# A change to a kernel

A Trainium2 kernel in raw Bass. Each change is traced through the code before it is run; then its result is given, and at the end why.

## The inputs

From the reference program:

~~~python
kernel_name = 'mk_recurrent_d1_jaxref_r8_216fce'
_drawn_inputs = setup_inputs
def setup_inputs(seed: int=0):
    np.random.seed(seed)
    _w = jnp.asarray
    def _L0_attn_setup():
        import jax, jax.numpy as jnp
        import numpy as np
        B, T, C, H = (2, 256, 256, 16)
        HD = C // H
        BASE = 10000.0
        def _rope_tables(seq_len, d):
            p = jnp.arange(d // 2, dtype=jnp.float32)
            theta = jnp.power(BASE, -2.0 ** p / d)
            pos = jnp.arange(1, seq_len + 1, dtype=jnp.float32)[:, None]
            c = pos * theta
            ang = jnp.concatenate([c, c], axis=-1)
            return (jnp.cos(ang), jnp.sin(ang))
        def _rope(x):
            d = x.shape[-1]
            cos, sin = _rope_tables(x.shape[-2], d)
            half = d // 2
            x_rot = jnp.concatenate([-x[..., half:], x[..., :half]], axis=-1)
            return x * cos + x_rot * sin
        key = jax.random.key(seed)
        k1, k2, k3 = jax.random.split(key, 3)
        x = jax.random.normal(k1, (B, T, C), dtype=jnp.float32)
        Wqkv = jax.random.normal(k2, (3 * C, C), dtype=jnp.float32) * 0.02
        bqkv = jnp.zeros((3 * C,), dtype=jnp.float32)
        Wo = jax.random.normal(k3, (C, C), dtype=jnp.float32) * 0.02
        bo = jnp.zeros((C,), dtype=jnp.float32)
        return {'x': x, 'Wqkv': Wqkv, 'bqkv': bqkv, 'Wo': Wo, 'bo': bo}
    _L0_attn_in = _L0_attn_setup()
    def _L0_ffn_setup():
        import math
        import jax, jax.numpy as jnp
        import numpy as np
        DIM = 256
        RANK = 8
        B, T = (4, 512)
        def _orthogonal(key, n):
            a = jax.random.normal(key, (n, n), dtype=jnp.float32)
            q, r = jnp.linalg.qr(a)
            q = q * jnp.sign(jnp.diagonal(r))[None, :]
            return q
        key = jax.random.key(seed)
        kx, kf = jax.random.split(key)
        x = jax.random.normal(kx, (B, T, DIM), dtype=jnp.float32)
        fkeys = jax.random.split(kf, RANK)
        factors = jnp.stack([_orthogonal(fkeys[r], DIM) * (r + 1) ** (-0.5) for r in range(RANK)])
        bias = jnp.zeros((DIM,), dtype=jnp.float32)
        return {'x': x, 'factors': factors, 'bias': bias}
    _L0_ffn_in = _L0_ffn_setup()
    _d = {'L0_attn_x': _L0_attn_in['x'], 'L0_attn_Wqkv': _L0_attn_in['Wqkv'], 'L0_attn_bqkv': _L0_attn_in['bqkv'], 'L0_attn_Wo': _L0_attn_in['Wo'], 'L0_attn_bo': _L0_attn_in['bo'], 'L0_ffn_factors': _L0_ffn_in['factors'], 'L0_ffn_bias': _L0_ffn_in['bias']}
    _x0 = _d['L0_attn_x']
    _d['L0_attn_x'] = jax.random.normal(jax.random.fold_in(jax.random.key(seed), 1), (4, 512, 256), dtype=_x0.dtype)
    del _x0
    return _d
def setup_inputs(seed=0):
    import zlib
    import numpy as np
    out = dict(_drawn_inputs(seed))
    spreads = {'L0_attn_bqkv': (0.0, 0.754), 'L0_attn_bo': (0.0, 0.397), 'L0_ffn_bias': (0.0, 0.8)}
    factors = {'L0_attn_Wqkv': 8.0, 'L0_attn_Wo': 4.974}
    for name, (base, spread) in spreads.items():
        noise = np.random.default_rng([zlib.crc32(name.encode()), seed]).standard_normal(out[name].shape)
        drawn = base * np.exp(spread * noise) if base else spread * noise
        out[name] = jnp.asarray(drawn.astype(out[name].dtype))
    for name, factor in factors.items():
        out[name] = (out[name] * factor).astype(out[name].dtype)
    return out
~~~

## The kernel

This version passes the check below. Parts that the changes do not touch are left out, as marked.

~~~python
from contextlib import ExitStack
import numpy as np
import concourse.bass as bass
from concourse import mybir
ALU = mybir.AluOpType
ACT = mybir.ActivationFunctionType
AX_X = mybir.AxisListType.X
F32 = mybir.dt.float32
F32R = mybir.dt.float32r
BF16 = mybir.dt.bfloat16
P = 128
B, T, C = 4, 512, 256
H, HD = 16, 16
HALF = HD // 2
RANK = 8
QT = T // P
KC = C // P
Q_PARTS = (0, 0, 1)
K_PARTS = (0, 1, 0)
PARTS = 2
SIDES = 2
ROWS = P // SIDES
SHIFT_ROWS = 2
DOT_ROWS = ROWS - SHIFT_ROWS
ROW_STEP = ROWS // HALF
GROUPS = H // 4
PAIRS = H // 2
UNITS = 2
UH = H // UNITS
UR = P // 2
UP = PAIRS // UNITS
UG = GROUPS // UNITS
PARITIES = 2
STACKED_PARTS = (Q_PARTS, K_PARTS)
PLACES = len(Q_PARTS) * 2
STACK_DMAS = 2 * PLACES
SPLITS = 4
EPS = 1e-5
MASKED = -1e30
LOWEST = -3e38
SPLIT_PRODUCTS = ((0, 0), (0, 1), (1, 0))
BANKS = 7
X_SLOTS = 3
PROB_SLOTS = 15
WARM_UP = 12
KEEP_WARM = 5
VECTOR_MASKS_FROM = 1
MAX_CHUNKS = 12
EXP_CHUNKS = 10
FILLS = 4
def side(head):
    return slice(head % SIDES * ROWS, head % SIDES * ROWS + ROWS)
def max_chunk(group, c):
    h = 4 * group
    if c < 4:
        return 3, [h + c]
    if c < 8:
        return 2, [h + c - 4]
    return (1 if c < 10 else 0), [h + c % 2, h + 2 + c % 2]
def max_column(b, head):
    pair, odd = divmod(head % UH, SIDES)
    if b == 0 and head < UH:
        return pair // 2 * 2 * SIDES + odd * 2 + pair % 2
    return odd * UP + pair
def exp_chunk(group, c):
    h = 4 * group + c % 2
    if c in (0, 1, 4, 5):
        return [(h + c // 4 * 2, 0, 0)]
    if c < 8:
        return [(h + c // 4 * 2, 1, 0), (h + c // 4 * 2, 3, 3 * P)]
    return [(h, 2, 0), (h + 2, 2, 2 * P)]
def prob_place(head, key_tile):
    for c in range(EXP_CHUNKS):
        for h, j, col in exp_chunk(head // 4, c):
            if (h, j) == (head, key_tile):
                return c, col
def masked_by_vector(b, heads):
    return len(heads) == 1 or b >= VECTOR_MASKS_FROM
SYNC, SCALAR, GPSIMD = range(3)
FIRST_QUEUES = ((SYNC, GPSIMD), (SYNC, SCALAR))
def first_dmas(queue):
    return sum(2 * STACKED_PARTS[n].count(part) for part in range(PARTS) for n in range(2)
               if FIRST_QUEUES[part][n] == queue)
def stack_rows(place):
    return slice(place, P - ROW_STEP + place + 1, ROW_STEP)
def shift_row(r):
    return slice(DOT_ROWS + r, ROWS + DOT_ROWS + r + 1, ROWS)
def in_pairs(steps, start, end):
    return [(start + (end - start) * (step[2] // 2 * 2 - steps[0][2]) / (steps[-1][2] + 1 - steps[0][2]), step)
            for step in steps]
def attention_steps(b, g):
    s = []
    before = b * GROUPS + g - 1
    gb, gg = before // GROUPS, before % GROUPS
    for c in range(EXP_CHUNKS):
        s.append((c, ("scores", b, g * EXP_CHUNKS + c)))
        if before >= 0:
            s += [(c, (kind, gb, gg)) for kind, at in VALUES_AT if at == c]
    return s
def spread(steps, start, end):
    return [(start + (end - start) * (c // 2 * 2) / EXP_CHUNKS, step) for c, step in steps]
def shift_pairs(kind, b, u):
    first = UP // 2 if (kind, b, u) == ("shift", 0, 0) else 0
    return slice(first, first + (UP // 2 if (b, u) == (0, 0) else UP))
CHAINS = (
# ... lines 106 to 140 left out
ATTENTION = ((1.223, 1.423), (1.436, 1.636), (1.931, 2.131), (2.131, 2.331), (2.331, 2.531), (2.531, 2.762),
             (3.616, 3.874), (3.883, 4.301), (4.301, 4.541), (5.132, 5.428), (5.688, 5.888), (6.660, 6.973),
             (6.979, 7.250), (7.253, 7.624), (7.624, 7.824), (7.824, 8.036))
MAXIMA = ((0.885, 1.016), (1.111, 1.231), (1.577, 1.698), (1.709, 1.829), (1.844, 1.964), (1.966, 2.198),
          (2.325, 2.537), (2.539, 2.742), (2.910, 3.121), (3.750, 4.033), (4.253, 4.616), (5.151, 5.392),
          (5.394, 5.810), (6.620, 6.757), (6.844, 6.964), (7.078, 7.376))
VALUES_AT = (("values", 2), ("take_o", 3), ("turn_o", 7))
# ... lines 148 to 161 left out
RING_KINDS = ("turn_x", "sum_factors", "project_qk", "project_vg", "maxima", "first_shift", "shift", "scores", "turn_o", "turn_y", "project_o",
              "end_turn_o", "end_turn_y")
def block_kernel(nc, x, wqk, bqk, wv, wo, factors, bias_rows, cos, sin, out):
    steps = plan()
    seen, nth, ring_order = {}, {}, []
    for step in steps:
        seen[step[0]] = seen.get(step[0], 0) + 1
# ... lines 169 to 175 left out
    ring_place = {step: n for n, step in enumerate(ring_order)}
    def count(kind, b, i=0):
        return nth[(kind, b, i)]
    def normalised(b):
        return QT * (count("normalise", b) - 1) + QT // 2
    with ExitStack() as ctx:
        def sb(name, shape, dt=F32):
            return ctx.enter_context(nc.sbuf_tensor(name, shape, dt))
        def bank(name):
            return ctx.enter_context(nc.psum_tensor(name, [P, 512], F32))
        def sem(name):
            return ctx.enter_context(nc.semaphore(name))
        ident = sb("ident", [P, P])
        ident_bf = sb("ident_bf", [P, P], BF16)
        later_k = sb("later_k", [P, T], BF16)
        cos_t = sb("cos_t", [P, T])
        sin_t = sb("sin_t", [P, T])
        wqk_sb = sb("wqk_sb", [P, 2, KC, 4 * P], F32R)
        bqk_sb = sb("bqk_sb", [P, 4])
        wvg_sb = sb("wvg_sb", [P, 2, KC, 2 * C], F32R)
        wo_sb = sb("wo_sb", [P, 2, KC, C], F32R)
# ... lines 197 to 209 left out
        qk = [[sb(f"stack_{n}{i}", [P, PAIRS, T], F32R) for n in "qk"] for i in range(2)]
        vaug = sb("vaug", [P, 2, QT, H, HD + 1])
        gate = sb("gate", [P, 2, QT, C])
        rowmax = sb("rowmax", [P, QT, UNITS, UH])
# ... lines 214 to 221 left out
        fac_end = KC * RANK * C
        fac = stage[:, 0:fac_end].rearrange("p (k r e) -> p k r e", k=KC, r=RANK)
        raw_qk = stage[:, fac_end:fac_end + KC * 4 * P].rearrange("p (k n) -> p k n", k=KC)
        raw_v, raw_o = (stage[:, a:a + KC * C].rearrange("p (k n) -> p k n", k=KC)
                        for a in (fac_end + KC * 4 * P, fac_end + KC * (4 * P + C)))
        o_ps = bank("o_ps")
        ring_ps = [bank(f"ring_ps{i}") for i in range(BANKS)]
        s_wqk = [sem(f"qk_weights_loaded{u}") for u in range(UNITS)]
        s_tables = sem("rotary_tables_loaded")
        s_wv = sem("v_weights_loaded")
        s_wo = sem("o_weights_loaded")
        s_first_x = [sem(f"first_x_loaded{i}") for i in range(2)]
        s_x = [sem(f"x_loaded{i}") for i in range(X_SLOTS)]
        s_consts = sem("constants_built")
        s_pool_own = sem("pool_own")
        s_dve_own = sem("dve_own")
        s_ones = sem("value_ones_set")
        s_rows = [[sem(f"stack_rows_set_{n}{i}") for n in "qk"] for i in range(PARITIES)]
        s_fac = [sem(f"factors_loaded{k}") for k in range(KC)]
        s_bias = sem("bias_loaded")
        s_split_high = sem("weights_high")
# ... lines 243 to 246 left out
        done_pe = {k: sem(f"pe_{k}") for k in RING_KINDS + ("values", "end_values")}
        taken = {k: sem(f"taken_{k}") for k in RING_KINDS + ("take_o", "end_values")}
# ... lines 249 to 271 left out
        out_v = out.rearrange("b (t p) c -> b p t c", p=P)
        def ring_bank(step):
            return ring_ps[ring_place[step] % BANKS]
        def wait_bank(pe, step):
            n = ring_place[step] - BANKS
            if n >= 0:
                before = ring_order[n]
                pe.wait_ge(taken[before[0]], nth[before])
        block = ctx.enter_context(nc.Block())
        def wait_stack(eng, b, u):
            others = 0
            if (b % PARITIES, u) == (0, 0):
                others = first_dmas(SCALAR) + first_dmas(GPSIMD)
                eng.wait_ge(s_first_stack[0], 16 * first_dmas(SCALAR))
                eng.wait_ge(s_first_stack[1], 16 * first_dmas(GPSIMD))
            eng.wait_ge(s_stack[b % PARITIES][u], 16 * (STACK_DMAS * (b // PARITIES + 1) - others))
        def rotary_signal(kind, b, u):
            return s_first_rotary[kind] if (b, u) == (0, 0) else s_rotary[kind]
        def wait_rotary(eng, kind, b, u):
            eng.wait_ge(rotary_signal(kind, b, u), 1 if (b, u) == (0, 0) else count(kind, b, u) - 1)
        def place(eng, b, u, n, part, placed=None):
            if part == 0:
# ... lines 294 to 296 left out
            if b < PARITIES and u == 0:
                eng.wait_ge(s_rows[b][n], FILLS)
            placed = placed or s_stack[b % PARITIES][u]
            for product, held in enumerate(STACKED_PARTS[n]):
                if held == part:
                    for half in range(2):
                        eng.dma_start(qk[b % PARITIES][n][stack_rows(2 * product + half), u * UP:(u + 1) * UP, :]
                                      .bitcast(F32), parts[n * UR:(n + 1) * UR, u, part, half, :].bitcast(F32)
                                      ).then_inc(placed, 16)
        def fill(eng, b, n, i):
            width = PAIRS // FILLS
            eng.memset(qk[b][n][:, i * width:(i + 1) * width, :].bitcast(F32), float(n)).then_inc(s_rows[b][n], 1)
        @block.sync
        def _(sp):
            for half in range(2):
                tiles = slice(half * QT // 2, (half + 1) * QT // 2)
                sp.dma_start(xbuf[:, 0, tiles], x_v[0, :, tiles]).then_inc(s_first_x[half], 16)
            sp.dma_start(cos_t[:], cos).then_inc(s_tables, 16)
            sp.dma_start(sin_t[:], sin).then_inc(s_tables, 16)
            sp.dma_start(bqk_sb[:], bqk).then_inc(s_tables, 16)
            for k in range(KC):
                sp.dma_start(fac[:, k], factors[:, k * P:(k + 1) * P, :].rearrange("r p e -> p r e")
                             ).then_inc(s_fac[k], 16)
            sp.dma_start(raw_v, wv.rearrange("(k p) n -> p k n", p=P)).then_inc(s_wv, 16)
            sp.dma_start(raw_o, wo.rearrange("(k p) n -> p k n", p=P)).then_inc(s_wo, 16)
            sp.dma_start(bias_sb[:], bias_rows).then_inc(s_bias, 16)
            for kind, b, i in steps:
                if kind == "load":
                    if i >= X_SLOTS:
                        sp.wait_ge(s_result, count("project_o", i - X_SLOTS, 1))
                    sp.dma_start(xbuf[:, i % X_SLOTS], x_v[i]).then_inc(s_x[i % X_SLOTS], 16)
                elif kind == "stack":
                    u, part = divmod(i, PARTS)
                    if b >= PARITIES and part == 0:
                        sp.wait_ge(done_pe["scores"], count("scores", b - PARITIES, (u + 1) * UG * EXP_CHUNKS - 1))
                    for n in range(2):
                        if (b, u) != (0, 0) or FIRST_QUEUES[part][n] == SYNC:
                            place(sp, b, u, n, part)
                elif kind == "store":
                    if b == B - 1:
                        sp.wait_ge(s_last_result, i + 1)
                    else:
                        sp.wait_ge(s_result, count("project_o", b, i))
                    sp.dma_start(out_v[b, :, 2 * i:2 * i + 2, :], result[:, i]).then_inc(s_out[i], 16)
            for i in range(2):
                sp.wait_ge(s_out[i], 16 * B)
        products = [(k, parts_of) for k in range(KC) for parts_of in SPLIT_PRODUCTS]
        def end_bank(half):
            return ring_bank(("end_values", B - 1, 1)) if half else o_ps
        def value_products(pe, ps, b, group, start, end):
            for j in range((end - 1) // P + 1):
                first = max(j * P, start)
                for s in range(4):
                    h = 4 * group + s
                    c, col = prob_place(h, j)
                    slot = ((b * GROUPS + group) * EXP_CHUNKS + c) % PROB_SLOTS
                    mm = pe.matmul(ps[32 * s:32 * s + HD + 1, first:end], vaug[:, b % 2, j, h, :],
                                   probs[:, slot, col + first - j * P:col + end - j * P],
                                   start=(j == 0), stop=((j + 1) * P >= end))
            return mm
        def output_products(pe, ps, i, some):
            for n, (k, (a, m)) in enumerate(some):
                for s in range(2):
                    t = 2 * i + s
                    mm = pe.matmul(ps[:, s * C:(s + 1) * C], yT[:, a, k, t * P:(t + 1) * P], wo_sb[:, m, k, :],
                                   start=(k == 0 and n == 0 and s == 0),
                                   stop=(k == KC - 1 and n == len(some) - 1 and s == 1))
            return mm
        @block.tensor
        def _(pe):
            pe.wait_ge(s_consts, 3)
            for _ in range(WARM_UP):
                pe.matmul(ring_ps[BANKS - 1][:, :], ident_bf[:], later_k[:], start=True, stop=True)
            for step in steps:
                kind, b, i = step
                if kind in RING_KINDS:
                    if step != ("project_o", B - 1, i) and (kind not in ("maxima", "scores") or i % 2 == 0):
                        wait_bank(pe, step)
                    ps = ring_bank(step)
                if kind == "turn_x":
                    for t in range(QT):
                        if b == 0 and t < QT // 2:
                            pe.wait_ge(s_first_xn, t + 1)
                        else:
                            pe.wait_ge(s_xn, normalised(b) - QT + t + 1)
                        mm = pe.transpose(ps[:, t * P:(t + 1) * P], xn[:, t, i * P:(i + 1) * P], ident[:])
                    mm.then_inc(done_pe[kind], 1)
                elif kind == "project_qk":
                    if b == 0 and i % 2 == 0:
                        pe.wait_ge(s_split, count("split", 0, i // 2))
                    pe.wait_ge(taken["turn_x"], count("turn_x", b, KC - 1))
                    for n, (k, (a, m)) in enumerate(products):
                        mm = pe.matmul(ps[:, :], wqk_sb[:, a, k, i * P:(i + 1) * P], xnT[:, m, k, :],
                                       start=(n == 0), stop=(n == len(products) - 1))
                    mm.then_inc(done_pe[kind], 1)
                elif kind == "keep_warm":
                    for _ in range(KEEP_WARM):
                        pe.matmul(ring_ps[BANKS - 1][:, :], ident_bf[:], later_k[:], start=True, stop=True)
                elif kind == "sum_factors":
                    for k in range(KC):
                        pe.wait_ge(s_fac[k], 16)
                        for r in range(RANK):
                            mm = pe.matmul(ps[:, k * C:(k + 1) * C], ident[:], fac[:, k, r, :],
                                           start=(k == 0 and r == 0), stop=(k == KC - 1 and r == RANK - 1))
                    mm.then_inc(done_pe[kind], 1)
                elif kind == "project_vg":
                    pe.wait_ge(taken["turn_x"], count("turn_x", b, KC - 1))
# ... lines 404 to 406 left out
                    for n, (k, (a, m)) in enumerate(products):
                        mm = pe.matmul(ps[:, :], xnT[:, a, k, i * P:(i + 1) * P], wvg_sb[:, m, k, :],
                                       start=(n == 0), stop=(n == len(products) - 1))
                    mm.then_inc(done_pe[kind], 1)
                elif kind == "maxima" and i % 2 == 0:
                    if i % (UG * MAX_CHUNKS) == 0:
                        unit = i // (UG * MAX_CHUNKS)
                        wait_stack(pe, b, unit)
                    wait_bank(pe, (kind, b, i + 1))
                    both = [(ring_bank((kind, b, n)), *max_chunk(n // MAX_CHUNKS, n % MAX_CHUNKS)) for n in (i, i + 1)]
                    count_heads = len(both[0][2])
                    for s in range(count_heads):
                        for ps, tile, heads in both:
                            h, width = heads[s], (tile + 1) * P
                            rows = slice(side(h).start, side(h).start + DOT_ROWS)
                            last = s == count_heads - 1 and masked_by_vector(b, heads)
                            mm = pe.matmul(ps[:, s * width:(s + 1) * width],
                                           qk[b % 2][0][rows, h // SIDES, tile * P:(tile + 1) * P],
                                           qk[b % 2][1][rows, h // SIDES, 0:width], start=(s == 0), stop=last)
                            if last:
                                mm.then_inc(done_pe[kind], 1)
                    for ps, tile, heads in both:
                        if not masked_by_vector(b, heads):
                            width = (tile + 1) * P
                            diagonal = ps[:, 0:len(heads) * width].rearrange("p (h k) -> p h k", k=width)[:, :, tile * P:]
                            later = later_k[:, T - P:].unsqueeze(1).broadcast_to([P, len(heads), P])
                            pe.matmul(diagonal, ident_bf[:], later, start=False, stop=True).then_inc(done_pe[kind], 1)
                elif kind in ("first_shift", "shift"):
                    pairs = shift_pairs(kind, b, i)
                    pe.wait_ge(taken["maxima"], count("maxima", b, (i * UG + pairs.stop // 2) * MAX_CHUNKS - 1))
                    for t in range(QT):
                        mm = pe.transpose(ps[0:SIDES * (pairs.stop - pairs.start), t * P:(t + 1) * P],
                                          rowmax[:, t, i, SIDES * pairs.start:SIDES * pairs.stop], ident[:])
                    mm.then_inc(done_pe[kind], 1)
                elif kind == "scores" and i % 2 == 0:
                    if b == 0 and i == 0:
                        pe.wait_ge(s_first_shift, 16 * SHIFT_ROWS)
                    if i % (UG * EXP_CHUNKS) == (EXP_CHUNKS if b == 0 and i < UG * EXP_CHUNKS else 0):
                        unit = i // (UG * EXP_CHUNKS)
                        pe.wait_ge(s_shift[b % PARITIES][unit], 16 * SHIFT_ROWS * (b // PARITIES + 1))
                    wait_bank(pe, (kind, b, i + 1))
                    both = [(ring_bank((kind, b, n)), exp_chunk(n // EXP_CHUNKS, n % EXP_CHUNKS)) for n in (i, i + 1)]
                    for n in range(len(both[0][1])):
                        for ps, blocks in both:
                            h, j, col = blocks[n]
                            pe.matmul(ps[:, col:col + T - j * P],
                                      qk[b % 2][1][side(h), h // SIDES, j * P:(j + 1) * P],
                                      qk[b % 2][0][side(h), h // SIDES, j * P:T], start=(n == 0), stop=False)
                    for ps, blocks in both:
                        if len(blocks) == 1:
                            diagonal = ps[:, 0:P]
                        else:
                            step_c = blocks[1][2] // P
                            diagonal = ps[:, :].rearrange("p (n q) -> p n q", q=P)[:, 0:step_c + 1:step_c, :]
                        own = ident_bf[:].unsqueeze(1).broadcast_to([P, len(blocks), P])
                        pe.matmul(diagonal, later_k[:, T - P:], own, start=False, stop=True
                                  ).then_inc(done_pe[kind], 1)
                elif kind == "values":
                    pe.wait_ge(taken["scores"], (b * GROUPS + i + 1) * EXP_CHUNKS)
                    n = count(kind, b, i)
                    if n > 1:
                        pe.wait_ge(taken["take_o"], n - 1)
                    if i == 0:
# ... lines 470 to 473 left out
                elif kind == "end_values":
                    if i == 0:
                        pe.wait_ge(taken["scores"], B * GROUPS * EXP_CHUNKS)
                        pe.wait_ge(taken["take_o"], B * GROUPS - 1)
                    else:
                        wait_bank(pe, step)
                    value_products(pe, end_bank(i), b, GROUPS - 1, i * T // 2, (i + 1) * T // 2
                                   ).then_inc(done_pe[kind], 1)
                elif kind == "end_turn_o":
                    pe.wait_ge(taken["end_values"], i + 1)
                    for t in range(i * QT // 2, (i + 1) * QT // 2):
                        mm = pe.transpose(ps[:, t * P:(t + 1) * P], oT[:, t * P:(t + 1) * P], ident[:])
                    mm.then_inc(done_pe[kind], 1)
                elif kind == "end_turn_y":
                    pe.wait_ge(taken["end_turn_o"], i + 1)
                    for t in range(i * QT // 2, (i + 1) * QT // 2):
                        mm = pe.transpose(ps[:, t * P:(t + 1) * P], y[:, t, C - P:], ident[:])
                    mm.then_inc(done_pe[kind], 1)
                elif kind == "turn_o":
                    pe.wait_ge(taken["take_o"], count("take_o", b, i))
                    for t in range(QT):
                        mm = pe.transpose(ps[:, t * P:(t + 1) * P], oT[:, t * P:(t + 1) * P], ident[:])
                    mm.then_inc(done_pe[kind], 1)
                elif kind == "turn_y":
                    pe.wait_ge(taken["turn_o"], count("turn_o", b, (i + 1) * GROUPS // KC - 1))
                    for t in range(QT):
                        mm = pe.transpose(ps[:, t * P:(t + 1) * P], y[:, t, i * P:(i + 1) * P], ident[:])
                    mm.then_inc(done_pe[kind], 1)
                elif kind == "begin_o":
                    wait_bank(pe, ("project_o", b, i))
# ... lines 504 to 519 left out
        def rotary_step(eng, kind, b, i):
            if kind == "rotate":
                eng.wait_ge(taken["project_qk"], count("project_qk", b, 2 * i + 1))
                eng.tensor_tensor(rotated[i][:, 0, :], rotated[i][:, 0, :], by_sin[:, 1, :], ALU.subtract)
                eng.tensor_tensor(rotated[i][:, 1, :], rotated[i][:, 1, :], by_sin[:, 0, :], ALU.add
                                  ).then_inc(rotary_signal(kind, b, i), 1)
            else:
                eng.wait_ge(s_high, count("high", b, i))
                eng.tensor_tensor(parts[:, i, 1], rotated[i], parts[:, i, 0].bitcast(F32), ALU.subtract
                                  ).then_inc(rotary_signal(kind, b, i), 1)
        @block.vector
        def _(dve):
            own = [0]
            def after(instruction):
                own[0] += 1
                instruction.then_inc(s_dve_own, 1)
                dve.wait_ge(s_dve_own, own[0])
            for i in range(FILLS):
                fill(dve, 0, 0, i)
            for step in steps:
# ... lines 540 to 564 left out
                if kind == "stats":
# ... lines 566 to 575 left out
                    if b > 0:
                        dve.wait_ge(s_xn, normalised(b - 1))
                    dve.tensor_scalar(rstd[:], moments[:, :, 1], EPS, None, ALU.add).then_inc(s_moments, 1)
                elif kind == "centre":
                    dve.wait_ge(s_pow, count("rstd", b))
                    dve.scalar_tensor_tensor(out=centre[:], in0=moments[:, :, 0], scalar=-1.0, in1=rstd[:],
                                             op0=ALU.mult, op1=ALU.mult).then_inc(s_rstd, 1)
                elif kind == "normalise" and b == 0:
                    dve.wait_ge(s_rstd, 1)
                    for t in range(QT // 2):
                        dve.tensor_scalar(xn[:, t, :], xbuf[:, 0, t, :], rstd[:, t:t + 1], centre[:, t:t + 1],
                                          ALU.mult, ALU.add).then_inc(s_first_xn, 1)
                elif kind == "split":
                    raw, split = weight_splits[i]
# ... lines 590 to 609 left out
                                             in1=cos_t[:], op0=ALU.add, op1=ALU.mult)
                    dve.scalar_tensor_tensor(out=by_sin[:, i % 2, :], in0=ps[:, :], scalar=bqk_sb[:, i:i + 1],
                                             in1=sin_t[:], op0=ALU.add, op1=ALU.mult
                                             ).then_inc(taken[kind], 1)
                elif kind in ("rotate", "low") and (b, i) == (0, 0):
                    rotary_step(dve, kind, b, i)
                elif kind == "maxima":
                    dve.wait_ge(done_pe[kind], count(kind, b, i))
                    if b == 0 and i == 0:
                        dve.wait_ge(s_consts, 3)
                    if b > 0 and i % (UG * MAX_CHUNKS) == 0:
                        unit = i // (UG * MAX_CHUNKS)
                        dve.wait_ge(done_pe["shift"], count("shift", b - 1, unit))
                    tile, heads = max_chunk(i // MAX_CHUNKS, i % MAX_CHUNKS)
                    width = (tile + 1) * P
                    unit, column = heads[0] // UH, max_column(b, heads[0])
                    if masked_by_vector(b, heads):
                        for s, h in enumerate(heads):
                            scores = ps[:, s * width:(s + 1) * width]
                            last = dve.tensor_tensor_reduce(scores, scores, later_k[:, T - width:], 1.0, LOWEST,
                                                            ALU.add, ALU.max,
                                                            rowmax[:, tile, unit, column + s:column + s + 1])
                    else:
                        last = dve.tensor_reduce(rowmax[:, tile, unit, column:column + len(heads)],
                                                 ps[:, 0:len(heads) * width].rearrange("p (h k) -> p h k", k=width),
                                                 AX_X, ALU.max)
                    last.then_inc(taken[kind], 1)
                elif kind in ("first_shift", "shift"):
                    pairs = shift_pairs(kind, b, i)
                    rows = slice(0, SIDES * (pairs.stop - pairs.start))
                    dve.wait_ge(s_shift_high, count(kind, b, i) + (kind == "shift"))
                    dve.scalar_tensor_tensor(out=shift[rows, 1, :], in0=ps[rows, :], scalar=-1.0,
                                             in1=shift[rows, 0, :].bitcast(F32), op0=ALU.mult, op1=ALU.subtract
# ... lines 643 to 656 left out
                elif kind == "project_o":
# ... lines 658 to 662 left out
                    if b < B - 1:
                        bias_o = bias_sb[:, 2 * C:].unsqueeze(1).broadcast_to([P, 2, C])
                        dve.tensor_tensor(result[:, i], out_ps, bias_o, ALU.add).then_inc(taken[kind], 1)
                    else:
                        dve.wait_ge(s_gate, b + 1)
# ... lines 668 to 674 left out
        def _(act):
# ... lines 676 to 682 left out
            for step in steps:
# ... lines 684 to 742 left out
                elif kind in ("first_shift", "shift"):
# ... lines 744 to 752 left out
                    rows = slice(0, SIDES * (pairs.stop - pairs.start))
                    act.activation(shift[rows, 0, :], ps[rows, :], ACT.Copy, scale=-1.0).then_inc(s_shift_high, 1)
                    act.wait_ge(taken[kind], n)
                    stacked = s_first_shift if kind == "first_shift" else s_shift[b % PARITIES][i]
                    for r in range(SHIFT_ROWS):
                        act.dma_start(qk[b % PARITIES][0][shift_row(r), i * UP + pairs.start:i * UP + pairs.stop, :]
                                      .bitcast(F32), shift[rows, r, :].bitcast(F32)).then_inc(stacked, 16)
                elif kind == "take_o":
                    n = count(kind, b, i)
# ... lines 762 to 765 left out
                elif kind == "end_take":
# ... lines 767 to 769 left out
                    half = slice(i * T // 2, (i + 1) * T // 2)
                    act.activation(oT[:, half], end_bank(i)[:, half], ACT.Copy).then_inc(taken["end_values"], 1)
                elif kind == "end_turn_y":
                    act.wait_ge(done_pe[kind], i + 1)
                    half = slice(i * T // 2, (i + 1) * T // 2)
                    act.activation(yT[:, 0, KC - 1, half], ps[:, half], ACT.Copy).then_inc(s_high_end, 1)
                elif kind == "turn_y":
                    act.wait_ge(done_pe[kind], count(kind, b, i))
                    if b > 0 and i == 0:
                        act.wait_ge(done_pe["project_o"], count("project_o", b - 1, 1))
                    act.activation(yT[:, 0, i, :], ps[:, :], ACT.Copy).then_inc(s_high_y, 1)
        @block.gpsimd
        def _(pool):
            own = [0]
            def after(instruction):
                own[0] += 1
                instruction.then_inc(s_pool_own, 1)
                pool.wait_ge(s_pool_own, own[0])
            after(pool.memset(ident[:], 0.0))
            pool.affine_select(out=ident[:], in_=ident[:], compare_op=ALU.not_equal, fill=1.0, base=0,
                               pattern=[[-1, P]], channel_multiplier=1).then_inc(s_consts, 1)
            pool.wait_ge(s_consts, 1)
            pool.tensor_copy(ident_bf[:], ident[:]).then_inc(s_consts, 1)
            after(pool.memset(later_k[:], 0.0))
            pool.affine_select(out=later_k[:, T - P:], in_=later_k[:, T - P:], compare_op=ALU.is_ge, fill=MASKED,
                               base=0, pattern=[[-1, P]], channel_multiplier=1).then_inc(s_consts, 1)
            after(pool.memset(minus_half[:], -0.5))
            for i in range(FILLS):
                fill(pool, 0, 1, i)
            for kind, b, i in steps:
                if kind == "rstd":
                    pool.wait_ge(s_moments, b + 1)
                    pool.tensor_tensor(rstd[:], rstd[:], minus_half[:], ALU.pow).then_inc(s_pow, 1)
                elif kind in ("rotate", "low") and (b, i) != (0, 0):
                    rotary_step(pool, kind, b, i)
                elif kind == "fill":
                    fill(pool, 1, 0, i)
                    fill(pool, 1, 1, i)
                elif kind == "stack_gpsimd":
                    for n in range(2):
                        if FIRST_QUEUES[i][n] == GPSIMD:
                            place(pool, b, 0, n, i, s_first_stack[1])
                elif kind == "bias_vg":
                    if b == 0:
                        pool.wait_ge(s_bias, 16)
                    pool.wait_ge(taken["project_vg"], count("project_vg", b, QT - 1))
                    for h in range(2):
                        heads = slice(h * H // 2, (h + 1) * H // 2)
                        bias_v = bias_sb[:, 0:C].rearrange("p (h d) -> p h d", h=H)[:, heads]
                        v = vaug[:, b % 2, :, heads, 0:HD]
                        last = pool.tensor_tensor(v, v, bias_v.unsqueeze(1).broadcast_to([P, QT, H // 2, HD]), ALU.add)
                    last.then_inc(s_values, 1)
                    bias_g = bias_sb[:, C:2 * C].unsqueeze(1).broadcast_to([P, QT, C])
                    pool.tensor_tensor(gate[:, b % 2], gate[:, b % 2], bias_g, ALU.add).then_inc(s_gate_z, 1)
                elif kind == "gate":
                    pool.wait_ge(s_gate_t, b + 1)
                    after(pool.tensor_scalar(gate_t[:], gate_t[:], 0.5, 0.5, ALU.mult, ALU.add))
                    silu = pool.tensor_tensor(gate[:, b % 2], gate[:, b % 2], gate_t[:], ALU.mult)
# ... lines 828 to 834 left out
                elif kind == "project_o" and b < B - 1:
                    n = count(kind, b, i)
                    pool.wait_ge(taken[kind], n)
                    pool.wait_ge(s_gate, b + 1)
                    pool.tensor_tensor(result[:, i], result[:, i], gate[:, b % 2, 2 * i:2 * i + 2, :], ALU.mult
                                       ).then_inc(s_gated, 1)
                    pool.wait_ge(s_gated, n)
                    pool.tensor_tensor(result[:, i], result[:, i], xbuf[:, b % X_SLOTS, 2 * i:2 * i + 2, :], ALU.add
                                       ).then_inc(s_result, 1)
def rope_tables():
    p = np.arange(HALF, dtype=np.float32)
    theta = np.power(np.float32(10000.0), -np.float32(2.0) ** p / np.float32(HD)).astype(np.float32)
    pos = np.arange(1, T + 1, dtype=np.float32)
    angle = (np.tile(np.repeat(theta, UP), 2 * SIDES)[:, None] * pos[None, :]).astype(np.float32)
    return np.cos(angle.astype(np.float64)).astype(np.float32), np.sin(angle.astype(np.float64)).astype(np.float32)
def kernel(L0_attn_x, L0_attn_Wqkv, L0_attn_bqkv, L0_attn_Wo, L0_attn_bo, L0_ffn_factors, L0_ffn_bias):
# ... lines 851 to 869 left out
    args = [nc.dram_tensor(n, a.shape, mybir.dt.from_np(a.dtype), kind="ExternalInput").ap()
            for n, a in arrays.items()]
    out = nc.dram_tensor("out", (B, T, C), F32, kind="ExternalOutput").ap()
# ... lines 873 to 875 left out
~~~

## The check

Each version is built for the chip and then run in the instruction-level simulator with its race detector on. The run must end, and the outputs must be finite and agree with the reference within bounds. A version can fail by a data race, a semaphore race, a deadlock, NaN or inf, wrong values, a read of memory that it has not written, or a refusal by the build. The simulator fills memory that was never written with NaN and refuses most reads of bytes that still belong to an earlier tile.

## Change 1, to the kernel above

~~~diff
--- before.py
+++ after.py
@@ -37,17 +37,16 @@
 SPLITS = 4
 EPS = 1e-5
 MASKED = -1e30
-LOWEST = -3e38
 SPLIT_PRODUCTS = ((0, 0), (0, 1), (1, 0))
 BANKS = 7
 X_SLOTS = 3
 PROB_SLOTS = 15
 WARM_UP = 12
 KEEP_WARM = 5
-VECTOR_MASKS_FROM = 1
 MAX_CHUNKS = 12
 EXP_CHUNKS = 10
 FILLS = 4
+REPEAT = (2, 1, 1, 1)
 def side(head):
     return slice(head % SIDES * ROWS, head % SIDES * ROWS + ROWS)
 def max_chunk(group, c):
@@ -74,8 +73,6 @@
         for h, j, col in exp_chunk(head // 4, c):
             if (h, j) == (head, key_tile):
                 return c, col
-def masked_by_vector(b, heads):
-    return len(heads) == 1 or b >= VECTOR_MASKS_FROM
 SYNC, SCALAR, GPSIMD = range(3)
 FIRST_QUEUES = ((SYNC, GPSIMD), (SYNC, SCALAR))
 def first_dmas(queue):
@@ -187,7 +184,7 @@
             return ctx.enter_context(nc.semaphore(name))
         ident = sb("ident", [P, P])
         ident_bf = sb("ident_bf", [P, P], BF16)
-        later_k = sb("later_k", [P, T], BF16)
+        masks = sb("masks", [P, 2, SIDES, P], BF16)
         cos_t = sb("cos_t", [P, T])
         sin_t = sb("sin_t", [P, T])
         wqk_sb = sb("wqk_sb", [P, 2, KC, 4 * P], F32R)
@@ -225,7 +222,8 @@
         raw_v, raw_o = (stage[:, a:a + KC * C].rearrange("p (k n) -> p k n", k=KC)
                         for a in (fac_end + KC * 4 * P, fac_end + KC * (4 * P + C)))
         o_ps = bank("o_ps")
-        ring_ps = [bank(f"ring_ps{i}") for i in range(BANKS)]
+        ring = ctx.enter_context(nc.psum_tensor("ring_ps", [P, BANKS, 512], F32))
+        ring_ps = [ring[:, i, :] for i in range(BANKS)]
         s_wqk = [sem(f"qk_weights_loaded{u}") for u in range(UNITS)]
         s_tables = sem("rotary_tables_loaded")
         s_wv = sem("v_weights_loaded")
@@ -233,6 +231,7 @@
         s_first_x = [sem(f"first_x_loaded{i}") for i in range(2)]
         s_x = [sem(f"x_loaded{i}") for i in range(X_SLOTS)]
         s_consts = sem("constants_built")
+        s_masks = sem("masks_built")
         s_pool_own = sem("pool_own")
         s_dve_own = sem("dve_own")
         s_ones = sem("value_ones_set")
@@ -277,6 +276,12 @@
             if n >= 0:
                 before = ring_order[n]
                 pe.wait_ge(taken[before[0]], nth[before])
+        def wait_two_banks(pe, step):
+            second = step[:2] + (step[2] + 1,)
+            n, m = ring_place[step] - BANKS, ring_place[second] - BANKS
+            if n < 0 or ring_order[n][0] != ring_order[m][0]:
+                wait_bank(pe, step)
+            wait_bank(pe, second)
         block = ctx.enter_context(nc.Block())
         def wait_stack(eng, b, u):
             others = 0
@@ -362,15 +367,20 @@
                                    start=(k == 0 and n == 0 and s == 0),
                                    stop=(k == KC - 1 and n == len(some) - 1 and s == 1))
             return mm
+        def masked(pe, diagonal, of_maxima, rows, half):
+            own = ident_bf[rows, rows].unsqueeze(1).broadcast_to([ROWS, diagonal.shape[1], ROWS])
+            return pe.matmul(diagonal[:, :, half * ROWS:(half + 1) * ROWS], masks[rows, of_maxima, half, :], own,
+                             start=False, stop=(half == 1))
         @block.tensor
         def _(pe):
-            pe.wait_ge(s_consts, 3)
+            warm = ident_bf[:].unsqueeze(1).broadcast_to([P, T // P, P])
+            pe.wait_ge(s_consts, 2)
             for _ in range(WARM_UP):
-                pe.matmul(ring_ps[BANKS - 1][:, :], ident_bf[:], later_k[:], start=True, stop=True)
+                pe.matmul(ring_ps[BANKS - 1][:, :], ident_bf[:], warm, start=True, stop=True)
             for step in steps:
                 kind, b, i = step
                 if kind in RING_KINDS:
-                    if step != ("project_o", B - 1, i) and (kind not in ("maxima", "scores") or i % 2 == 0):
+                    if step != ("project_o", B - 1, i) and (kind not in ("maxima", "scores")):
                         wait_bank(pe, step)
                     ps = ring_bank(step)
                 if kind == "turn_x":
@@ -391,7 +401,7 @@
                     mm.then_inc(done_pe[kind], 1)
                 elif kind == "keep_warm":
                     for _ in range(KEEP_WARM):
-                        pe.matmul(ring_ps[BANKS - 1][:, :], ident_bf[:], later_k[:], start=True, stop=True)
+                        pe.matmul(ring_ps[BANKS - 1][:, :], ident_bf[:], warm, start=True, stop=True)
                 elif kind == "sum_factors":
                     for k in range(KC):
                         pe.wait_ge(s_fac[k], 16)
@@ -412,25 +422,26 @@
                     if i % (UG * MAX_CHUNKS) == 0:
                         unit = i // (UG * MAX_CHUNKS)
                         wait_stack(pe, b, unit)
-                    wait_bank(pe, (kind, b, i + 1))
+                        if b == 0 and i == 0:
+                            pe.wait_ge(s_masks, 1)
+                    wait_two_banks(pe, step)
                     both = [(ring_bank((kind, b, n)), *max_chunk(n // MAX_CHUNKS, n % MAX_CHUNKS)) for n in (i, i + 1)]
                     count_heads = len(both[0][2])
-                    for s in range(count_heads):
+                    for turn in range(REPEAT[b]):
+                        for s in range(count_heads):
+                            for ps, tile, heads in both:
+                                h, width = heads[s], (tile + 1) * P
+                                rows = slice(side(h).start, side(h).start + DOT_ROWS)
+                                pe.matmul(ps[:, s * width:(s + 1) * width],
+                                          qk[b % 2][0][rows, h // SIDES, tile * P:(tile + 1) * P],
+                                          qk[b % 2][1][rows, h // SIDES, 0:width], start=(s == 0),
+                                          stop=(s == count_heads - 1 and turn < REPEAT[b] - 1))
+                    for half in range(SIDES):
                         for ps, tile, heads in both:
-                            h, width = heads[s], (tile + 1) * P
-                            rows = slice(side(h).start, side(h).start + DOT_ROWS)
-                            last = s == count_heads - 1 and masked_by_vector(b, heads)
-                            mm = pe.matmul(ps[:, s * width:(s + 1) * width],
-                                           qk[b % 2][0][rows, h // SIDES, tile * P:(tile + 1) * P],
-                                           qk[b % 2][1][rows, h // SIDES, 0:width], start=(s == 0), stop=last)
-                            if last:
-                                mm.then_inc(done_pe[kind], 1)
-                    for ps, tile, heads in both:
-                        if not masked_by_vector(b, heads):
                             width = (tile + 1) * P
-                            diagonal = ps[:, 0:len(heads) * width].rearrange("p (h k) -> p h k", k=width)[:, :, tile * P:]
-                            later = later_k[:, T - P:].unsqueeze(1).broadcast_to([P, len(heads), P])
-                            pe.matmul(diagonal, ident_bf[:], later, start=False, stop=True).then_inc(done_pe[kind], 1)
+                            keys = ps[:, 0:count_heads * width].rearrange("p (h k) -> p h k", k=width)
+                            mm = masked(pe, keys[:, :, tile * P:], 1, side(heads[0]), half)
+                    mm.then_inc(done_pe[kind], 2)
                 elif kind in ("first_shift", "shift"):
                     pairs = shift_pairs(kind, b, i)
                     pe.wait_ge(taken["maxima"], count("maxima", b, (i * UG + pairs.stop // 2) * MAX_CHUNKS - 1))
@@ -444,7 +455,7 @@
                     if i % (UG * EXP_CHUNKS) == (EXP_CHUNKS if b == 0 and i < UG * EXP_CHUNKS else 0):
                         unit = i // (UG * EXP_CHUNKS)
                         pe.wait_ge(s_shift[b % PARITIES][unit], 16 * SHIFT_ROWS * (b // PARITIES + 1))
-                    wait_bank(pe, (kind, b, i + 1))
+                    wait_two_banks(pe, step)
                     both = [(ring_bank((kind, b, n)), exp_chunk(n // EXP_CHUNKS, n % EXP_CHUNKS)) for n in (i, i + 1)]
                     for n in range(len(both[0][1])):
                         for ps, blocks in both:
@@ -452,15 +463,12 @@
                             pe.matmul(ps[:, col:col + T - j * P],
                                       qk[b % 2][1][side(h), h // SIDES, j * P:(j + 1) * P],
                                       qk[b % 2][0][side(h), h // SIDES, j * P:T], start=(n == 0), stop=False)
-                    for ps, blocks in both:
-                        if len(blocks) == 1:
-                            diagonal = ps[:, 0:P]
-                        else:
-                            step_c = blocks[1][2] // P
-                            diagonal = ps[:, :].rearrange("p (n q) -> p n q", q=P)[:, 0:step_c + 1:step_c, :]
-                        own = ident_bf[:].unsqueeze(1).broadcast_to([P, len(blocks), P])
-                        pe.matmul(diagonal, later_k[:, T - P:], own, start=False, stop=True
-                                  ).then_inc(done_pe[kind], 1)
+                    for half in range(SIDES):
+                        for ps, blocks in both:
+                            step_c = blocks[-1][2] // P
+                            diagonal = ps[:, :].rearrange("p (n q) -> p n q", q=P)[:, 0:step_c + 1:max(step_c, 1), :]
+                            mm = masked(pe, diagonal, 0, side(blocks[0][0]), half)
+                    mm.then_inc(done_pe[kind], 2)
                 elif kind == "values":
                     pe.wait_ge(taken["scores"], (b * GROUPS + i + 1) * EXP_CHUNKS)
                     n = count(kind, b, i)
@@ -613,27 +621,30 @@
                                              ).then_inc(taken[kind], 1)
                 elif kind in ("rotate", "low") and (b, i) == (0, 0):
                     rotary_step(dve, kind, b, i)
-                elif kind == "maxima":
-                    dve.wait_ge(done_pe[kind], count(kind, b, i))
-                    if b == 0 and i == 0:
-                        dve.wait_ge(s_consts, 3)
+                elif kind == "maxima" and i % 2 == 0:
+                    dve.wait_ge(done_pe[kind], count(kind, b, i + 1))
                     if b > 0 and i % (UG * MAX_CHUNKS) == 0:
                         unit = i // (UG * MAX_CHUNKS)
                         dve.wait_ge(done_pe["shift"], count("shift", b - 1, unit))
                     tile, heads = max_chunk(i // MAX_CHUNKS, i % MAX_CHUNKS)
-                    width = (tile + 1) * P
-                    unit, column = heads[0] // UH, max_column(b, heads[0])
-                    if masked_by_vector(b, heads):
-                        for s, h in enumerate(heads):
-                            scores = ps[:, s * width:(s + 1) * width]
-                            last = dve.tensor_tensor_reduce(scores, scores, later_k[:, T - width:], 1.0, LOWEST,
-                                                            ALU.add, ALU.max,
-                                                            rowmax[:, tile, unit, column + s:column + s + 1])
+                    width, many, unit = (tile + 1) * P, len(heads), heads[0] // UH
+                    first, second = (max_column(b, h) for h in (heads[0], heads[0] + 1))
+                    found = rowmax[:, tile, unit, :]
+                    place_one = ring_place[step] % BANKS
+                    if place_one < BANKS - 1:
+                        apart = second - first
+                        of_both = (found[:, first:second + 1:apart] if many == 1 else
+                                   found.rearrange("p (o n) -> p o n", n=apart)[:, first // apart:first // apart + 2,
+                                                                                first % apart:first % apart + many])
+                        keys = ring[:, place_one:place_one + 2, 0:many * width]
+                        if many > 1:
+                            keys = keys.rearrange("p o (h k) -> p o h k", k=width)
+                        dve.tensor_reduce(of_both, keys, AX_X, ALU.max).then_inc(taken[kind], 2)
                     else:
-                        last = dve.tensor_reduce(rowmax[:, tile, unit, column:column + len(heads)],
-                                                 ps[:, 0:len(heads) * width].rearrange("p (h k) -> p h k", k=width),
-                                                 AX_X, ALU.max)
-                    last.then_inc(taken[kind], 1)
+                        for n, column in enumerate((first, second)):
+                            keys = ring_bank((kind, b, i + n))[:, 0:many * width].rearrange("p (h k) -> p h k", k=width)
+                            dve.tensor_reduce(found[:, column:column + many], keys, AX_X, ALU.max
+                                              ).then_inc(taken[kind], 1)
                 elif kind in ("first_shift", "shift"):
                     pairs = shift_pairs(kind, b, i)
                     rows = slice(0, SIDES * (pairs.stop - pairs.start))
@@ -790,16 +801,24 @@
                                pattern=[[-1, P]], channel_multiplier=1).then_inc(s_consts, 1)
             pool.wait_ge(s_consts, 1)
             pool.tensor_copy(ident_bf[:], ident[:]).then_inc(s_consts, 1)
-            after(pool.memset(later_k[:], 0.0))
-            pool.affine_select(out=later_k[:, T - P:], in_=later_k[:, T - P:], compare_op=ALU.is_ge, fill=MASKED,
-                               base=0, pattern=[[-1, P]], channel_multiplier=1).then_inc(s_consts, 1)
             after(pool.memset(minus_half[:], -0.5))
-            for i in range(FILLS):
-                fill(pool, 0, 1, i)
+            low_side = y[:].rearrange("p t c -> p (t c)")[:, 0:P * SIDES].bitcast(BF16).rearrange(
+                "p (m h q) -> p m h q", m=2, h=SIDES)
+            for built, base in ((masks, 0), (low_side, ROWS)):
+                after(pool.memset(built[:, :, :, :], 0.0))
+                after(pool.affine_select(out=built[:, 0], in_=built[:, 0], compare_op=ALU.is_ge, fill=MASKED,
+                                         base=-base, pattern=[[ROWS, SIDES], [-1, P]], channel_multiplier=1))
+                after(pool.affine_select(out=built[:, 1], in_=built[:, 1], compare_op=ALU.is_ge, fill=MASKED,
+                                         base=base, pattern=[[-ROWS, SIDES], [1, P]], channel_multiplier=-1))
+            pool.tensor_copy(masks[ROWS:P], low_side[ROWS:P]).then_inc(s_masks, 1)
+            pool.wait_ge(s_masks, 1)
             for kind, b, i in steps:
                 if kind == "rstd":
                     pool.wait_ge(s_moments, b + 1)
                     pool.tensor_tensor(rstd[:], rstd[:], minus_half[:], ALU.pow).then_inc(s_pow, 1)
+                    if b == 0:
+                        for n in range(FILLS):
+                            fill(pool, 0, 1, n)
                 elif kind in ("rotate", "low") and (b, i) != (0, 0):
                     rotary_step(pool, kind, b, i)
                 elif kind == "fill":
~~~

### Trace

1. The hunks, in order.
   - Constants: `LOWEST`, `VECTOR_MASKS_FROM` and `masked_by_vector` go; `REPEAT = (2, 1, 1, 1)` comes.
   - SBUF: `later_k` becomes `masks` [128, 2, 2, 128] BF16.
   - PSUM: seven bank tensors become one `ring` [128, 7, 512], with `ring_ps[i]` as slices.
   - Semaphores: `s_masks` is new; `s_consts` now ends at 2.
   - Helpers: `wait_two_banks` and `masked` are new.
   - PE: warm-up operand, generic bank wait, maxima loop, both mask matmuls, `then_inc(done_pe[kind], 2)`.
   - DVE: one reduce over two banks, `taken` raised by 2.
   - Pool: mask construction through `y`; the k-stack fills move to the `rstd` step.

2. Space. `later_k` took 512 × 2 = 1024 bytes per partition; `masks` takes 2·2·128·2 = 1024. PSUM is 7 × 2 KiB plus `o_ps` 2 KiB = 16 KiB, all eight banks. Each `ring[:, i, :]` is 2048 bytes, one bank if the tensor starts on a bank, which it does with only bank-sized tensors present.

3. Are the mask values right? `masked` gives out[m, n, q] = `masks[rows.start + q, of_maxima, half, m]`.
   - Scores (index 0): m is the key, query = 64·half + q. The first build keeps p + 64h − key ≥ 0; for p = 0..63 that is key ≤ query.
   - The low build has base −64, so p = 64..127 gives q = p − 64 and the same rule.
   - Maxima (index 1): m is the query, the key is 64h + q. Base 0 keeps m − 64h − p ≥ 0; base +64 keeps m − 64h − (p − 64) ≥ 0. Both are key ≤ query.
   - The copy `masks[ROWS:P], low_side[ROWS:P]` puts the second build under the right rows. Values are correct.

4. Who writes and reads those bytes? Every pool memset and select is wrapped in `after`, so the copy starts after a completion wait, which also covers the page's warning about Q7 cores. `low_side` is 256 fp32 of `y`, 512 BF16 = 2·2·128, all memset first. `pe.wait_ge(s_masks, 1)` precedes the first maxima. Could a later writer of `y` overtake the copy? `y` is consumed by `turn_y` after `turn_o`, which depends on values, scores and maxima, all behind `s_masks` on the PE. The allocation and writers of `y` are in omitted lines; the printed use as [P, QT, C] in fp32 transposes agrees with the view.

5. Constants. The pool raises `s_consts` once for `ident` and once for `ident_bf`; the PE now waits for 2 and reads `ident_bf` only. The removed DVE wait for 3 guarded DVE reads of `later_k`, which are gone.

6. Warm operand: `ident_bf` broadcast to [128, 4, 128] against `ring_ps[6][:, :]`, [128, 512]. Both stream 512 columns. The ranks differ; the Trainium skill does not say whether a builder objects, and the hardware patterns allow both. This remains a small build risk.

7. Does `REPEAT` double the scores of batch 0? Turn 0: s = 0 has `start`, s = 1 lands on other columns. Turn 1: s = 0 has `start` again. The Trainium skill's PSUM page states that such a matmul clears the bits of the whole bank and overwrites, so s = 1, with cleared bits, overwrites too. Turn 1 rewrites the same values. `stop` closes turn 0; in the last turn `stop` is left to `half == 1` of the mask, whose columns have their bits set and so accumulate.

8. Row tiles and banks. Chunk i has an even head, chunk i+1 an odd one: rows 0–63 and 64–127. For two-head chunks `[h, h + 2]` parity is equal, so `side(heads[0])` fits the whole bank. Each bank therefore sees one row tile, masks included (K = 64). Scores: chunk 2 holds (h, 1, 0), (h, 3, 384), so step_c = 3 and slice 0:4:3; chunk 8 gives 0:3:2; chunk 0 gives 0:1:1. All name the diagonal blocks.

9. Is one increment on the last matmul enough for both banks? The Trainium skill's TensorE page gives matmuls as completing in program order, across row tiles as well. The increment is 2: the pair moves from 0 to 2, then 4, so a reader waiting for 1 or 2 is met only after both. A rule of thumb says compute semaphores step by 1; nothing printed rejects 2, which counts as a second small risk.

10. `wait_two_banks`. Place 0: n = −7, short circuit, `wait_bank(step)` does nothing. Place 6: n = −1, m = 0: waits for ring entry 0. Place 14: n = 7, m = 8: with equal kinds only the later count is awaited, which is no smaller than the first; with different kinds both are. The generic wait is now skipped for maxima and scores, and both even branches call the helper. No wait is lost, given that one kind's `taken` rises in order.

11. DVE addressing needs ring places of i and i+1 to be adjacent. `in_pairs` gives both the same time, and in `attention_steps` only non-ring steps sit within a pair ("values" at 2; "turn_o" follows chunk 7). `plan` itself is partly omitted. Place 5 reads banks 5 and 6; place 6 takes the two-reduce branch for banks 6 and 0. A multi-bank read by one instruction is listed as allowed.

12. Columns of `rowmax`. Batch 0, unit 0: heads 0 and 1 give 0 and 2, apart 2; many = 2 writes groups 0:2, entries 0:2, i.e. columns 0,1 and 2,3. Head 4: first = 4, groups 2:4. Batch 1, pair 2: first 2, second 6, apart 4: groups 0:2, entries 2:4. Single head 2, batch 0: first 1, second 3, slice 1:4:2. All match `max_column`. Last trip, head 14: pair 3, columns 3 and 7, slice 3:8:4. The input is at most [P, 2, 2, 256], three free dimensions.

13. DVE waits `count(kind, b, i + 1)` at the even step; the PE issues both chunks at its even step. No cycle arises. `shift` waits end on odd i, so on full pairs.

14. Moved fills. `place` waits `s_rows[0][1]` ≥ 4; the fills come at `rstd` 0, needing only `s_moments`. Stacking comes after normalisation, later in pool order too. For u = 1 the sync queue has no `s_rows` wait; rotary work for (0, 1) runs on the pool after the fills. The wait at the head of `place` is omitted, and the move does not change that relation.

15. Weighing. No certain fault emerged. Residual risks are the warm operand's rank, the increment of 2, the omitted definition of `y`, and adjacency in `plan`. The riskiest new access is the two-bank reduce, closed by `dve.wait_ge(done_pe[kind], count(kind, b, i + 1))`. A pass is forecast.

Verdict before the run: it passes the check (chance of passing: 82 in 100).

### Result

The version passed the check.

## Why change 1 passed

A near version failed with a data race:

~~~text
RaceCondition: Serialization hazard (Pool instruction with Q7 core 0 writing SBUF partitions 64-79 then Pool instruction with Q7 core 4 writing SBUF partitions 64-79): the earlier instruction is Pool instruction #13 and engine Pool is only synchronized with Pool instructions through #9 when the current instruction issues; two Q7 cores both reading, or both writing, the same 16 SBUF partitions at the same time can corrupt data and hang the Pool engine (seen on trn2 hardware). Make the Pool engine wait for the earlier instruction's completion before it issues the current one.
Earlier instruction:
[cut]
~~~

From that version to this one (the hunks that bear on the fault; 5 others are left out):

~~~diff
--- before.py
+++ after.py
@@ -233,4 +232,5 @@
         s_x = [sem(f"x_loaded{i}") for i in range(X_SLOTS)]
         s_consts = sem("constants_built")
+        s_masks = sem("masks_built")
         s_pool_own = sem("pool_own")
         s_dve_own = sem("dve_own")
@@ -799,18 +802,22 @@
             pool.wait_ge(s_consts, 1)
             pool.tensor_copy(ident_bf[:], ident[:]).then_inc(s_consts, 1)
-            after(pool.memset(masks[:], 0.0))
-            for below in range(SIDES):
-                rows = slice(below * ROWS, (below + 1) * ROWS)
-                pool.affine_select(out=masks[rows, 0], in_=masks[rows, 0], compare_op=ALU.is_ge, fill=MASKED, base=0,
-                                   pattern=[[ROWS, SIDES], [-1, P]], channel_multiplier=1).then_inc(s_consts, 1)
-                pool.affine_select(out=masks[rows, 1], in_=masks[rows, 1], compare_op=ALU.is_ge, fill=MASKED, base=0,
-                                   pattern=[[-ROWS, SIDES], [1, P]], channel_multiplier=-1).then_inc(s_consts, 1)
             after(pool.memset(minus_half[:], -0.5))
-            for i in range(FILLS):
-                fill(pool, 0, 1, i)
+            low_side = y[:].rearrange("p t c -> p (t c)")[:, 0:P * SIDES].bitcast(BF16).rearrange(
+                "p (m h q) -> p m h q", m=2, h=SIDES)
+            for built, base in ((masks, 0), (low_side, ROWS)):
+                after(pool.memset(built[:, :, :, :], 0.0))
+                after(pool.affine_select(out=built[:, 0], in_=built[:, 0], compare_op=ALU.is_ge, fill=MASKED,
+                                         base=-base, pattern=[[ROWS, SIDES], [-1, P]], channel_multiplier=1))
+                after(pool.affine_select(out=built[:, 1], in_=built[:, 1], compare_op=ALU.is_ge, fill=MASKED,
+                                         base=base, pattern=[[-ROWS, SIDES], [1, P]], channel_multiplier=-1))
+            pool.tensor_copy(masks[ROWS:P], low_side[ROWS:P]).then_inc(s_masks, 1)
+            pool.wait_ge(s_masks, 1)
             for kind, b, i in steps:
                 if kind == "rstd":
                     pool.wait_ge(s_moments, b + 1)
                     pool.tensor_tensor(rstd[:], rstd[:], minus_half[:], ALU.pow).then_inc(s_pow, 1)
+                    if b == 0:
+                        for n in range(FILLS):
+                            fill(pool, 0, 1, n)
                 elif kind in ("rotate", "low") and (b, i) != (0, 0):
                     rotary_step(pool, kind, b, i)
~~~

It holds because a Pool instruction that starts at partition 64 is fenced on both sides. As the message's core 0 on partitions 64-79 shows, cores count from the operand's start partition, so `pool.tensor_copy(masks[ROWS:P], low_side[ROWS:P])` has core 0 write partitions 64-79. In an instruction starting at 0, core 4 writes them. Before the copy, the last `affine_select` is wrapped in `after`. Behind it, `pool.wait_ge(s_masks, 1)` holds back `rstd`, the fills and the rest. The mask selects now cover all partitions from 0, so each core keeps its own rows.

The near version wrote `masks[rows, 0]` and `masks[rows, 1]` with `rows` at 64-127 for `below` = 1. Those selects only raised `s_consts`, and Pool did not wait for them. Next came `pool.memset(minus_half[:], -0.5)`, full height, as its use with `rstd[:]` in the `pow` step implies. The message reports core 0, then core 4, on 64-79, with Pool synchronised only through #9 while the earlier instruction is #13. The pair is likely the last of these selects and that memset; the message as cut does not name them. The rule, two cores both writing the same 16 partitions without a completion wait, comes from the message. The bytes need not be shared: these are different tensors.

On a chip. No chip run of this version is shown, and a pass in the simulator leaves that open.

The trace in hindsight. The forecast was right, but step 4 closed the Pool risk only in part. It saw the wait before the copy and credited `pe.wait_ge(s_masks, 1)`; it never noticed the start at partition 64 or the Pool wait behind the copy.

Step 4, "Every pool memset and select is wrapped in `after`", is false: the select on `ident` uses `then_inc(s_consts, 1)`, and `fill` raises `s_rows`; the mask builds are wrapped.

Step 12, "Last trip, head 14", is false: the last pair starts at i = 46, c = 10, heads [12, 14], many = 2, first 2 and second 6, so columns 2, 3 and 6, 7.

Step 5, "reads `ident_bf` only", holds for the warm-up alone: the PE also reads `ident` in its transposes and in `sum_factors`, which the same wait for 2 covers.

The result settles, for build and simulator, the broadcast warm operand, increments of 2 and the two-bank read. Steps 4, 11 and 14 leaned on omitted lines for `y`, `plan` and `place`.

To carry over. When a Pool instruction is added on a partition slice that does not start at 0, check that Pool waits for completion both before and after it wherever neighbouring Pool instructions touch the same 16-partition groups through different cores, even in other tensors.
